# A change to a kernel

A Trainium2 kernel in Tile for eight cores. Each change is traced through the code before it is run; then its result is given, and at the end why.

## The inputs

From the reference program:

~~~python
kernel_name = 'mk_conv_preact_d2_conv_nchw192_r2_d7508c'
~~~

The reference program's inputs, by name, type and shape, before any split over the cores:

~~~text
x: bfloat16 [8, 96, 48, 48]
L0_conv_in_proj_w: bfloat16 [384, 96]
L0_conv_conv_w: bfloat16 [192, 1, 3, 3]
L0_conv_conv_b: bfloat16 [192]
L0_conv_x_proj_w: bfloat16 [4, 44, 192]
L0_conv_dt_w: bfloat16 [4, 192, 12]
L0_conv_dt_b: bfloat16 [4, 192]
L0_conv_A_logs: bfloat16 [768, 16]
L0_conv_Ds: bfloat16 [768]
L0_conv_ln_w: bfloat16 [192]
L0_conv_ln_b: bfloat16 [192]
L0_conv_out_proj_w: bfloat16 [96, 192]
L1_conv_w_qkv: bfloat16 [288, 96]
L1_conv_w_dw: bfloat16 [288, 1, 3, 3]
L1_conv_w_proj: bfloat16 [96, 96]
~~~

## The kernel

This version passes the check below.

~~~python
import numpy as np
import ml_dtypes
import concourse.bass as bass
from concourse import mybir
from concourse.kernels.custom_comms import mesh
BF = mybir.dt.bfloat16
F32 = mybir.dt.float32
ALU = mybir.AluOpType
AF = mybir.ActivationFunctionType
AX = mybir.AxisListType
NB = 8
C = 96
DI = 192
H = 48
W = 48
L = H * W
TS = L // 8
OWN = DI // 8
HD = 12
SCALE = HD ** -0.5
GROUPS = [list(range(8))]
ALL8 = ("core_a", "core_b", "hbm")
KBASE = {0: 0, 2: 24, 1: 64, 3: 88}
POOL_HC = (3, 8)
AT0 = 9.7
AT1 = 20.6
def input_shard_spec():
    return {
        "L0_conv_dt_w": (None, ALL8, None),
        "L0_conv_dt_b": (None, ALL8),
    }
def _tables():
    bf = ml_dtypes.bfloat16
    mask = np.zeros((8, 96, 2), np.float32)
    mask[1:, :, 0] = 1.0
    mask[:7, :, 1] = 1.0
    ohu = np.zeros((8, 96, 2, 64), np.float32)
    for r in range(8):
        for d in range(OWN):
            c = OWN * r + d
            ohu[r, c % 96, c // 96, d] = 1.0
            ohu[r, c % 96, c // 96, OWN + d] = 1.0
    sel = np.zeros((128, 3, 32), np.float32)
    for p in range(128):
        for g in range(3):
            sel[p, g, 8 * g + p // 16] = 1.0
    gavg = np.zeros((96, 96), np.float32)
    for a in range(96):
        for b in range(96):
            if a // 3 == b // 3:
                gavg[a, b] = 1.0 / 3.0
    nb = np.zeros((128, 128), np.float32)
    for p in range(128):
        for q in range(128):
            if p // 32 == q // 32 and p % 32 < 24 and q % 32 < 24 and (p % 32) // 12 == (q % 32) // 12:
                nb[p, q] = 1.0
    cen = np.zeros((96, 2, 2, 96), np.float32)
    for a in range(2):
        for o in range(2):
            cen[:, a, o, :] = -1.0 / DI
            if a == o:
                cen[:, a, o, :] += np.eye(96)
    seln = np.zeros((8, 96), np.float32)
    for h in range(8):
        seln[h, 12 * h:12 * h + 12] = 1.0
    return dict(mask=mask, ohu=ohu.astype(bf), sel=sel.astype(bf), gavg=gavg,
                nb=nb.astype(bf), cen=cen, seln=seln.astype(bf),
                ident=np.eye(128, dtype=np.float32).astype(bf))
def kernel(tc, ins, outs):
    nc = tc.nc
    out = outs[0]
    x = ins["x"]
    pid = nc.partition_id()
    tab = {k: nc.inline_tensor(v, name="tab_" + k) for k, v in _tables().items()}
    with (
        tc.sbuf_pool(name="wts", bufs=1) as wp,
        tc.sbuf_pool(name="big", bufs=1) as bp,
        tc.tile_pool(name="dram", bufs=2, space=bass.MemoryType.DRAM) as dp,
        tc.psum_pool(name="ps", bufs=1) as pp,
    ):
        def work():
            return pp.tile([128, 512], F32, name="wk", tag="wk", bufs=2)
        def load(name, shape, src, dt=BF, eng=None):
            t = wp.tile(shape, dt, name=name)
            (eng or nc.sync).dma_start(out=t[:], in_=src)
            return t
        xo = bp.tile([96, L], BF, name="xo", tag="xxall", bufs=2)
        nc.sync.dma_start(out=xo[:], in_=x[bass.ds(pid, 1), :, :, :].rearrange("o c h w -> c (o h w)"))
        xs = wp.tile([96, 8, 8, 48], BF, name="xs")
        xr = x[:, :, :, :].rearrange("b c h w -> c b h w")
        nc.scalar.dma_start(out=xs[:, :, 1:7, :], in_=xr[:, :, bass.ds(pid * 6, 6), :])
        nc.scalar.dma_start(out=xs[:, :, 0:1, :], in_=xr[:, :, bass.ds((pid * 6 + 47) % 48, 1), :])
        nc.scalar.dma_start(out=xs[:, :, 7:8, :], in_=xr[:, :, bass.ds((pid * 6 + 6) % 48, 1), :])
        gavg = load("gavg", [96, 96], tab["gavg"][:, :], F32)
        mask = load("mask", [96, 1, 2], tab["mask"][bass.ds(pid, 1), :, :].rearrange("o c m -> c o m"), F32)
        ident = load("ident", [128, 128], tab["ident"][:, :])
        inw = load("inw", [96, 4, 96], ins["L0_conv_in_proj_w"][:, :].rearrange("(a o) c -> o a c", a=4))
        cw = load("cw", [96, 2, 9], ins["L0_conv_conv_w"][:, :, :, :].rearrange("(a o) i u v -> o a (i u v)", a=2))
        cb16 = load("cb16", [96, 2], ins["L0_conv_conv_b"][:].rearrange("(a o) -> o a", a=2))
        xpw = ins["L0_conv_x_proj_w"]
        xpB = wp.tile([128, 192], BF, name="xpB")
        for i, k in enumerate((0, 2, 1, 3)):
            nc.gpsimd.dma_start(out=xpB[32 * i:32 * i + 32, :], in_=xpw[k, 12:44, :])
        xpd = load("xpd", [12, 4, 192], xpw[:, 0:12, :].rearrange("k r c -> r k c"), eng=nc.gpsimd)
        dtT = load("dtT", [12, 4, OWN], ins["L0_conv_dt_w"][:, :, :].rearrange("k d r -> r k d"), eng=nc.gpsimd)
        dtb16 = wp.tile([128, 1], BF, name="dtb16")
        nc.vector.memset(dtb16[:], 0.0)
        for k in range(4):
            nc.gpsimd.dma_start(out=dtb16[KBASE[k]:KBASE[k] + OWN, :], in_=ins["L0_conv_dt_b"][k, :].unsqueeze(1))
        al16 = wp.tile([128, 4, 3], BF, name="al16")
        alv = ins["L0_conv_A_logs"][:, :].rearrange("(k d) n -> k (d n)", k=4)
        for k in range(4):
            nc.gpsimd.dma_start(out=al16[:, k, :], in_=alv[k, bass.ds(pid * (OWN * 16), OWN * 16)].rearrange("(g p) -> p g", g=3))
        ds16 = wp.tile([96, 2, 4], BF, name="ds16")
        dsv = ins["L0_conv_Ds"][:].rearrange("(k a c) -> c a k", k=4, a=2)
        for a in range(2):
            nc.gpsimd.dma_start(out=ds16[:, a, :], in_=dsv[:, a, :])
        lnw16 = load("lnw16", [96, 2], ins["L0_conv_ln_w"][:].rearrange("(a c) -> c a", a=2), eng=nc.gpsimd)
        lnb16 = load("lnb16", [96, 2], ins["L0_conv_ln_b"][:].rearrange("(a c) -> c a", a=2), eng=nc.gpsimd)
        ohu = load("ohu", [96, 2, 64], tab["ohu"][bass.ds(pid, 1), :, :, :].rearrange("o c a m -> c (o a) m"))
        sel = load("sel", [128, 3, 32], tab["sel"][:, :, :])
        opw = load("opw", [96, 192], ins["L0_conv_out_proj_w"][:, :], eng=nc.gpsimd)
        wq = wp.tile([64, 96], BF, name="wq")
        dwq = wp.tile([64, 9], BF, name="dwq")
        nc.vector.memset(wq[:], 0.0)
        nc.vector.memset(dwq[:], 0.0)
        for i, r in enumerate((0, 12, 32)):
            nc.gpsimd.dma_start(out=wq[r:r + 12, :], in_=ins["L1_conv_w_qkv"][bass.ds(pid * 12 + 96 * i, 12), :])
            nc.gpsimd.dma_start(out=dwq[r:r + 12, :], in_=ins["L1_conv_w_dw"][:, :, :, :].rearrange("o i u v -> o (i u v)")[bass.ds(pid * 12 + 96 * i, 12), :])
        wpr = load("wpr", [96, 96], ins["L1_conv_w_proj"][:, :], eng=nc.gpsimd)
        nb = load("nb", [128, 128], tab["nb"][:, :])
        cen = load("cen", [96, 2, 2, 96], tab["cen"][:, :, :, :], F32)
        cenb = wp.tile([96, 2, 2, 96], BF, name="cenb")
        nc.vector.tensor_copy(cenb[:], cen[:])
        seln = load("seln", [8, 96], tab["seln"][:, :])
        def const(name, val, p=128):
            t = wp.tile([p, 1], F32, name=name)
            nc.vector.memset(t[:], val)
            return t
        eps5 = const("eps5", 1e-5)
        ln20 = const("ln20", 10.0 * float(np.log(2.0)))
        nshift = const("nshift", -SCALE)
        ones96 = wp.tile([96, 96], BF, name="ones96")
        nc.vector.memset(ones96[:], 1.0)
        def gn_coeffs(mv, ab, tagp):
            e2 = bp.tile([96, 2], F32, name="gne", tag="gne", bufs=2)
            nc.vector.tensor_mul(e2[:, 1:2], mv[:, 0:1], mv[:, 0:1])
            nc.vector.tensor_add(e2[:, 1:2], e2[:, 1:2], mv[:, 1:2])
            nc.vector.tensor_copy(e2[:, 0:1], mv[:, 0:1])
            ps = work()
            nc.tensor.matmul(ps[0:96, 0:2], gavg[:], e2[:], start=True, stop=True)
            g = bp.tile([96, 4], F32, name="gng", tag="gng", bufs=2)
            nc.vector.tensor_copy(g[:, 0:2], ps[0:96, 0:2])
            nc.vector.tensor_mul(g[:, 2:3], g[:, 0:1], g[:, 0:1])
            nc.vector.tensor_sub(g[:, 3:4], g[:, 1:2], g[:, 2:3])
            nc.scalar.activation(g[:, 3:4], g[:, 3:4], AF.Ln, bias=eps5[0:96, :])
            nc.scalar.activation(ab[:, 0:1], g[:, 3:4], AF.Exp, scale=-0.5)
            nc.vector.scalar_tensor_tensor(ab[:, 1:2], g[:, 0:1], -1.0, ab[:, 0:1], ALU.mult, ALU.mult)
        nc.scalar.preload_act_table_set("natural_log_exp_and_others")
        st = bp.tile([96, 5, 6], F32, name="st1")
        for i in range(5):
            nc.vector.bn_stats(st[:, i, :], xo[:, 512 * i:min(512 * i + 512, L)])
        mv1 = bp.tile([96, 2], F32, name="mv1")
        nc.vector.bn_aggr(mv1[:], st[:])
        ab1 = bp.tile([96, 2], F32, name="ab1")
        gn_coeffs(mv1, ab1, "x")
        abg = wp.tile([96, 8, 2], F32, name="abg")
        mesh.tile_mesh_allgather_device(tc, abg[:], ab1[:], "R P F -> S P R F", replica_groups=GROUPS, stream="y")
        abm = wp.tile([96, 2, 8, 2], F32, name="abm")
        for e in range(2):
            nc.vector.tensor_scalar_mul(abm[:, e, :, :], abg[:], mask[:, 0, e:e + 1])
        W1T = wp.tile([96, 9, 2, 96], BF, name="W1T")
        t9 = bp.tile([96, 2, 9, 96], BF, name="t9", tag="xxall", bufs=2)
        for a in range(2):
            nc.vector.tensor_tensor(
                t9[:, a, :, :], inw[:, a, :].unsqueeze(1).to_broadcast([96, 9, 96]),
                cw[:, a, :].unsqueeze(2).to_broadcast([96, 9, 96]), ALU.mult)
        def transposes(dst2d, srcs, copy_eng):
            n = len(srcs)
            for i0 in range(0, n, 8):
                m = min(8, n - i0)
                ps = pp.tile([128, 8, 128], BF, name="tp", tag="wk", bufs=2)
                wmax = 0
                for j in range(m):
                    s = srcs[i0 + j]
                    r, cc = s.shape[0], s.shape[1]
                    wmax = r
                    nc.tensor.transpose(ps[0:cc, j, 0:r], s, ident[0:r, 0:r])
                copy_eng(dst2d[:, i0 * wmax:(i0 + m) * wmax].rearrange("p (m r) -> p m r", m=m), ps[0:96, 0:m, 0:wmax])
        def acopy(o, i):
            nc.scalar.activation(o, i, AF.Copy)
        def vcopy(o, i):
            nc.vector.tensor_copy(o, i)
        transposes(W1T[:].rearrange("p t a o -> p (t a o)"), [t9[:, a, t, :] for t in range(9) for a in range(2)], acopy)
        WzT = wp.tile([96, 2, 96], BF, name="WzT")
        transposes(WzT[:].rearrange("p a o -> p (a o)"), [inw[:, 2 + a, :] for a in range(2)], vcopy)
        cb = wp.tile([96, 2], F32, name="cb")
        nc.vector.tensor_copy(cb[:], cb16[:])
        WBC = wp.tile([96, 2, 128], BF, name="WBC")
        transposes(WBC[:].rearrange("p a o -> p (a o)"), [xpB[:, 96 * a:96 * a + 96] for a in range(2)], vcopy)
        Wdt = wp.tile([96, 2, 2, 64], BF, name="Wdt")
        nc.vector.memset(Wdt[:], 0.0)
        psd = work()
        for a in range(2):
            for o in range(2):
                for j in range(2):
                    k = o + 2 * j
                    col = (a * 2 + o) * 48 + 24 * j
                    nc.tensor.matmul(psd[0:96, col:col + 24], xpd[:, k, 96 * a:96 * a + 96], dtT[:, k, :], start=True, stop=True)
        nc.vector.tensor_copy(Wdt[:, :, :, 0:48], psd[0:96, 0:192].rearrange("p (a o m) -> p a o m", a=2, o=2))
        dtb = wp.tile([128, 1], F32, name="dtb")
        nc.vector.tensor_copy(dtb[:], dtb16[:])
        Acol = wp.tile([128, 4, 3], F32, name="Acol")
        nc.scalar.activation(Acol[:], al16[:], AF.Exp)
        nc.vector.tensor_scalar_mul(Acol[:], Acol[:], -1.0)
        dsum = wp.tile([96, 2], F32, name="dsum")
        nc.vector.tensor_reduce(dsum[:], ds16[:], axis=AX.X, op=ALU.add)
        Wsk = wp.tile([96, 2, 32], BF, name="Wsk")
        nc.vector.memset(Wsk[:], 0.0)
        for a in range(2):
            nc.vector.tensor_scalar_mul(Wsk[:, a, 0:24], ohu[:, a, 0:24], dsum[:, a:a + 1])
        lnw = wp.tile([96, 2], F32, name="lnw")
        lnb = wp.tile([96, 2], F32, name="lnb")
        nc.vector.tensor_copy(lnw[:], lnw16[:])
        nc.vector.tensor_copy(lnb[:], lnb16[:])
        WoT = wp.tile([96, 2, 96], BF, name="WoT")
        transposes(WoT[:].rearrange("p a o -> p (a o)"), [opw[:, 96 * a:96 * a + 96] for a in range(2)], vcopy)
        WqT = wp.tile([96, 9, 64], BF, name="WqT")
        t9q = bp.tile([64, 9, 96], BF, name="t9q", tag="xxall", bufs=2)
        nc.vector.tensor_tensor(t9q[:], wq[:].unsqueeze(1).to_broadcast([64, 9, 96]),
                                dwq[:].unsqueeze(2).to_broadcast([64, 9, 96]), ALU.mult)
        transposes(WqT[:].rearrange("p t o -> p (t o)"), [t9q[:, t, :] for t in range(9)], vcopy)
        WpT = wp.tile([96, 96], BF, name="WpT")
        transposes(WpT[:], [wpr[:]], vcopy)
        xnp = [wp.tile([96, 8, 52], BF, name=f"xnp{i}") for i in range(2)]
        pad2 = [wp.tile([96, 50, 52], BF, name=f"pad2{i}") for i in range(1)]
        vaug = [wp.tile([128, 18, 32], BF, name=f"vaug{i}") for i in range(2)]
        nc.gpsimd.memset(pad2[0][:], 0.0)
        qq = wp.tile([64, L], BF, name="qq")
        kk = wp.tile([64, L], BF, name="kk")
        nc.vector.memset(qq[:], -1.0)
        nc.vector.memset(kk[:], 1.0)
        for i in range(2):
            nc.gpsimd.memset(xnp[i][:], 0.0)
            nc.gpsimd.memset(vaug[i][:], 0.0)
            nc.gpsimd.memset(vaug[i][:, :, 12:13], 1.0)
        units = []
        def at(t, fn, *args):
            units.append((t, len(units), fn, args))
        S = [dict() for _ in range(NB)]
        def stage1_x(b):
            xp = xnp[b % 2]
            nc.vector.tensor_scalar(xp[:, 1:7, 2:50], xs[:, b, 1:7, :], abg[:, b, 0:1], abg[:, b, 1:2], ALU.mult, ALU.add)
            nc.vector.tensor_scalar(xp[:, 0, 2:50], xs[:, b, 0, :], abm[:, 0, b, 0:1], abm[:, 0, b, 1:2], ALU.mult, ALU.add)
            nc.vector.tensor_scalar(xp[:, 7, 2:50], xs[:, b, 7, :], abm[:, 1, b, 0:1], abm[:, 1, b, 1:2], ALU.mult, ALU.add)
        def stage1(b):
            D = S[b]
            xp = xnp[b % 2]
            xxs = bp.tile([96, 2, 288], BF, name="xxs", tag="xxs", bufs=2)
            z1 = bp.tile([96, 2, 288], BF, name="z1", tag="z1", bufs=4)
            D["z1"], D["xxs"] = z1, xxs
            for a in range(2):
                ps = work()
                for t in range(9):
                    dy, dx = t // 3, t % 3
                    nc.tensor.matmul(ps[0:96, 0:288], W1T[:, t, a, :], xp[:, dy:dy + 6, 1 + dx:49 + dx], start=t == 0, stop=t == 8)
                nc.scalar.activation(xxs[:, a, :], ps[0:96, 0:288], AF.Gelu, bias=cb[:, a:a + 1])
            for a in range(2):
                ps = work()
                nc.tensor.matmul(ps[0:96, 0:288], WzT[:, a, :], xp[:, 1:7, 2:50], start=True, stop=True)
                nc.scalar.activation(z1[:, a, :], ps[0:96, 0:288], AF.Gelu)
        def stage1_cc(b):
            D = S[b]
            xxall = bp.tile([96, 8, 576], BF, name="xxall", tag="xxall", bufs=2)
            mesh.tile_mesh_allgather_device(tc, xxall[:], D["xxs"][:].rearrange("p a f -> p (a f)"), "R P F -> S P R F", replica_groups=GROUPS, stream="y")
            D["xxall"] = xxall
        def prep_mm(b, lo, hi, c):
            xxall = S[b]["xxall"]
            whv = xxall[:].rearrange("p t (a h w) -> p a w t h", a=2, h=6)
            ps = work()
            for a in range(2):
                nc.tensor.matmul(ps[0:64, 0:288], lo(a), xxall[:, c, 288 * a:288 * a + 288], start=a == 0, stop=a == 1)
                nc.tensor.matmul(ps[64:128, 0:288], hi(a), whv[:, a, 6 * c:6 * c + 6], start=a == 0, stop=a == 1)
            return ps
        def prep_delta(b, c):
            if c == 0:
                S[b]["delta"] = bp.tile([128, L], BF, name="delta", tag="delta", bufs=2)
            ps = prep_mm(b, lambda a: Wdt[:, a, 0, :], lambda a: Wdt[:, a, 1, :], c)
            nc.scalar.activation(S[b]["delta"][:, 288 * c:288 * c + 288], ps[:, 0:288], AF.Softplus, bias=dtb[:])
        def prep_bc(b, c):
            if c == 0:
                S[b]["bcd"] = dp.tile([128, L], BF, name="bcd")
            if c % 2 == 0:
                S[b]["bcs"] = bp.tile([128, 576], BF, name="bcs", tag="bcs", bufs=2)
            ps = prep_mm(b, lambda a: WBC[:, a, 0:64], lambda a: WBC[:, a, 64:128], c)
            nc.scalar.activation(S[b]["bcs"][:, 288 * (c % 2):288 * (c % 2) + 288], ps[:, 0:288], AF.Copy)
            if c % 2 == 1:
                nc.sync.dma_start(out=S[b]["bcd"][:, 288 * c - 288:288 * c + 288], in_=S[b]["bcs"][:])
        def prep_u(b, c):
            if c == 0:
                S[b]["du"] = bp.tile([128, L], BF, name="du", tag="du", bufs=2)
            ps = prep_mm(b, lambda a: ohu[:, a, :], lambda a: ohu[:, a, :], c)
            nc.scalar.activation(S[b]["du"][:, 288 * c:288 * c + 288], ps[:, 0:288], AF.Copy)
        def prep_du(b):
            nc.vector.tensor_tensor(S[b]["du"][:], S[b]["delta"][:], S[b]["du"][:], ALU.mult)
        BCOFF = {0: 0, 2: 32, 1: 64, 3: 96}
        ORD = (0, 2, 1, 3)
        def ymm(b, c, lhsT, rhs, first, last):
            g = c % 4
            nc.tensor.matmul(S[b]["y"][32 * g:32 * g + 32, c // 4, 0:288], lhsT, rhs, start=first, stop=last, tile_position=(0, 32 * g))
        def scan_skip(b):
            S[b]["y"] = pp.tile([128, 2, 512], F32, name="y", tag="y", bufs=1)
            for a in range(2):
                for c in range(8):
                    ymm(b, c, Wsk[:, a, :], S[b]["xxall"][:, c, 288 * a:288 * a + 288], a == 0, False)
        def scan_load(b, i):
            D = S[b]
            k, g = ORD[i // 3], i % 3
            if g == 0:
                o = BCOFF[k]
                D["B", k] = bp.tile([128, L], BF, name="Br", tag="Br", bufs=2)
                D["C", k] = bp.tile([128, L], BF, name="Cr", tag="Cr", bufs=2)
                nc.sync.dma_start(out=D["B", k][:], in_=D["bcd"][o:o + 16, :].unsqueeze(0).to_broadcast([8, 16, L]))
                nc.sync.dma_start(out=D["C", k][:], in_=D["bcd"][o + 16:o + 32, :].unsqueeze(0).to_broadcast([8, 16, L]))
            r0 = KBASE[k] + 8 * g
            D["dr", i] = bp.tile([128, L], BF, name="dr", tag="dr", bufs=2)
            D["ur", i] = bp.tile([128, L], BF, name="ur", tag="ur", bufs=2)
            nc.sync.dma_start(out=D["dr", i][:], in_=D["delta"][r0:r0 + 8, :].unsqueeze(1).to_broadcast([8, 16, L]))
            nc.sync.dma_start(out=D["ur", i][:], in_=D["du"][r0:r0 + 8, :].unsqueeze(1).to_broadcast([8, 16, L]))
        def scan_pre(b, i):
            D = S[b]
            k, g = ORD[i // 3], i % 3
            D["dA", i] = bp.tile([128, L], F32, name="dA", tag="dA", bufs=3)
            nc.scalar.activation(D["dA", i][:], D["dr", i][:], AF.Exp, scale=Acol[:, k, g:g + 1])
            D["dB", i] = bp.tile([128, L], BF, name="dB", tag="dB", bufs=3)
            nc.gpsimd.tensor_tensor(D["dB", i][:], D["ur", i][:], D["B", k][:], ALU.mult)
        def scan_tile(b, i):
            D = S[b]
            k, g = ORD[i // 3], i % 3
            dA, dB = D["dA", i], D["dB", i]
            h = bp.tile([128, L], BF, name="h", tag="h", bufs=3)
            if k < 2:
                nc.vector.tensor_tensor_scan(h[:], dA[:], dB[:], 0.0, ALU.mult, ALU.add)
            else:
                nc.vector.tensor_tensor_scan(h[:, ::-1], dA[:, ::-1], dB[:, ::-1], 0.0, ALU.mult, ALU.add)
            D["h", i] = h
        def scan_hc(b, i):
            D = S[b]
            k, g = ORD[i // 3], i % 3
            h = D["h", i]
            eng = nc.gpsimd if i in POOL_HC else nc.vector
            eng.tensor_tensor(h[:], h[:], D["C", k][:], ALU.mult)
        def scan_y(b, i):
            D = S[b]
            k, g = ORD[i // 3], i % 3
            h = D["h", i]
            hv = h[:].rearrange("p (w h) -> p h w", w=48)
            for c in range(8):
                rhs = h[:, 288 * c:288 * c + 288] if k % 2 == 0 else hv[:, 6 * c:6 * c + 6, :]
                ymm(b, c, sel[:, g, :], rhs, False, i == 11)
        def out_y(b):
            ysb = bp.tile([128, 2, 288], BF, name="ysb", tag="ysb", bufs=1)
            nc.vector.tensor_copy(ysb[:], S[b]["y"][:, :, 0:288])
            yd = dp.tile([8, OWN, 288], BF, name="yd")
            S[b]["yd"] = yd
            for a in range(4):
                nc.sync.dma_start(out=yd[:].rearrange("(e a) d f -> a d e f", a=4)[a], in_=ysb[32 * a:32 * a + 24, :, :])
        def out_cc(b):
            yr = dp.tile([8, OWN, 288], BF, name="yr")
            S[b]["yr"] = yr
            mesh.tile_mesh_alltoall_device(tc, yr[:].flatten(), S[b]["yd"][:].flatten(), "R (S c) -> S (R c)", replica_groups=GROUPS, stream="y")
        def mid_in(b):
            yin = bp.tile([96, 2, 288], BF, name="yin", tag="yin", bufs=1)
            nc.sync.dma_start(out=yin[:], in_=S[b]["yr"][:].rearrange("(a s) p f -> (s p) a f", a=2))
            S[b]["yin"] = yin
        def mid_cen(b):
            D = S[b]
            D["cy"] = bp.tile([96, 2, 288], BF, name="cy", tag="cy", bufs=1)
            D["csq"] = bp.tile([96, 2, 288], BF, name="csq", tag="csq", bufs=1)
            D["pc"] = []
            for o in range(2):
                ps = work()
                for a in range(2):
                    nc.tensor.matmul(ps[0:96, 0:288], cenb[:, a, o, :], D["yin"][:, a, :], start=a == 0, stop=a == 1)
                nc.scalar.activation(D["csq"][:, o, :], ps[0:96, 0:288], AF.Square)
                D["pc"].append(ps)
        def mid_cy(b):
            D = S[b]
            for o in range(2):
                nc.vector.tensor_copy(D["cy"][:, o, :], D["pc"][o][0:96, 0:288])
        def mid_var(b):
            D = S[b]
            ps = work()
            for a in range(2):
                nc.tensor.matmul(ps[0:96, 0:288], ones96[:], D["csq"][:, a, :], start=a == 0, stop=a == 1)
            var = bp.tile([96, 288], F32, name="var", tag="var", bufs=1)
            nc.scalar.activation(var[:], ps[0:96, 0:288], AF.Ln, scale=1.0 / DI, bias=eps5[0:96, :])
            D["rst"] = bp.tile([96, 288], BF, name="rst", tag="rst", bufs=1)
            nc.scalar.activation(D["rst"][:], var[:], AF.Exp, scale=-0.5)
        def mid_lt(b):
            D = S[b]
            t = bp.tile([96, 2, 288], BF, name="lt", tag="lt", bufs=1)
            D["lt"] = t
            nc.vector.tensor_tensor(t[:], D["cy"][:], D["rst"][:].unsqueeze(1).to_broadcast([96, 2, 288]), ALU.mult)
            for a in range(2):
                nc.vector.tensor_scalar(t[:, a, :], t[:, a, :], lnw[:, a:a + 1], lnb[:, a:a + 1], ALU.mult, ALU.add)
            nc.vector.tensor_mul(t[:], t[:], D["z1"][:])
        def mid_op(b):
            D = S[b]
            D["po"] = work()
            for a in range(2):
                nc.tensor.matmul(D["po"][0:96, 0:288], WoT[:, a, :], D["lt"][:, a, :], start=a == 0, stop=a == 1)
        def mid_x1(b):
            D = S[b]
            x1 = bp.tile([96, 288], F32, name="x1", tag="x1", bufs=2)
            D["x1"] = x1
            nc.vector.tensor_tensor(x1[:], D["po"][0:96, 0:288], xs[:, b, 1:7, :].rearrange("p h w -> p (h w)"), ALU.add)
            x1b = bp.tile([96, 300], BF, name="x1b", tag="x1b", bufs=1)
            D["x1b"] = x1b
            nc.vector.tensor_copy(x1b[:, 0:288], x1[:])
            st1b = bp.tile([96, 6], F32, name="st1b", tag="st1b", bufs=1)
            nc.vector.bn_stats(st1b[:], x1[:])
            nc.vector.tensor_copy(x1b[:, 288:294], st1b[:])
            nc.vector.tensor_tensor(x1b[:, 294:300], st1b[:], x1b[:, 288:294], ALU.subtract)
        def mid_cc(b):
            D = S[b]
            D["x1all"] = bp.tile([96, 8, 300], BF, name="x1all", tag="oall", bufs=1)
            mesh.tile_mesh_allgather_device(tc, D["x1all"][:], D["x1b"][:], "R P F -> S P R F", replica_groups=GROUPS, stream="y")
        def mid_st(b):
            D = S[b]
            x1all = D["x1all"]
            mv = bp.tile([96, 2], F32, name="mv", tag="mv", bufs=1)
            st2 = bp.tile([96, 8, 6], F32, name="st2", tag="st2", bufs=1)
            nc.vector.tensor_tensor(st2[:], x1all[:, :, 288:294], x1all[:, :, 294:300], ALU.add)
            nc.vector.bn_aggr(mv[:], st2[:])
            e2 = bp.tile([96, 2], F32, name="gne", tag="gne", bufs=2)
            nc.vector.tensor_copy(e2[:, 0:1], mv[:, 0:1])
            nc.vector.scalar_tensor_tensor(e2[:, 1:2], mv[:, 0:1], mv[:, 0:1], mv[:, 1:2], ALU.mult, ALU.add)
            D["pg"] = work()
            nc.tensor.matmul(D["pg"][0:96, 0:2], gavg[:], e2[:], start=True, stop=True)
        def mid_g(b):
            D = S[b]
            g = bp.tile([96, 4], F32, name="gng", tag="gng", bufs=2)
            nc.vector.tensor_copy(g[:, 0:2], D["pg"][0:96, 0:2])
            nc.vector.scalar_tensor_tensor(g[:, 2:3], g[:, 0:1], -1.0, g[:, 0:1], ALU.mult, ALU.mult)
            nc.vector.tensor_add(g[:, 3:4], g[:, 1:2], g[:, 2:3])
            ab = bp.tile([96, 2], F32, name="ab2", tag="ab2", bufs=2)
            D["ab"], D["g"] = ab, g
            nc.scalar.activation(g[:, 3:4], g[:, 3:4], AF.Ln, bias=eps5[0:96, :])
            nc.scalar.activation(ab[:, 0:1], g[:, 3:4], AF.Exp, scale=-0.5)
        def mid_pad(b):
            D = S[b]
            ab = D["ab"]
            nc.vector.scalar_tensor_tensor(ab[:, 1:2], D["g"][:, 0:1], -1.0, ab[:, 0:1], ALU.mult, ALU.mult)
            nc.vector.tensor_scalar(
                pad2[0][:, 1:49, 2:50].rearrange("p (t h) w -> p t h w", t=8),
                D["x1all"][:, :, 0:288].rearrange("p t (h w) -> p t h w", h=6),
                ab[:, 0:1], ab[:, 1:2], ALU.mult, ALU.add)
        def mid_conv(b, hh, o, tts):
            D = S[b]
            key = ("qkr", "vr")[o]
            if hh == 0 and tts[0] == 0:
                D[key] = bp.tile([128, 576], BF, name=key, tag=key, bufs=1)
            if tts[0] == 0:
                D["pcv"] = work()
            ps = D["pcv"]
            for tt in tts:
                dy, dx = tt // 3, tt % 3
                for g in range(4):
                    r0 = 12 * g + 6 * hh
                    nc.tensor.matmul(ps[32 * g:32 * g + 32, 0:288], WqT[:, tt, 32 * o:32 * o + 32], pad2[0][:, r0 + dy:r0 + dy + 6, 1 + dx:49 + dx],
                                     start=tt == 0, stop=tt == 8, tile_position=(0, 32 * g))
            if tts[-1] == 8:
                nc.scalar.activation(D[key][:, 288 * hh:288 * hh + 288], ps[:, 0:288], AF.Copy)
        def mid_sq(b):
            D = S[b]
            D["sq"] = bp.tile([128, 576], BF, name="sq", tag="sq", bufs=1)
            nc.vector.tensor_mul(D["sq"][:], D["qkr"][:], D["qkr"][:])
        def mid_nb(b):
            D = S[b]
            D["pn"] = []
            for hh in range(2):
                ps = work()
                nc.tensor.matmul(ps[:, 0:288], nb[:], D["sq"][:, 288 * hh:288 * hh + 288], start=True, stop=True)
                D["pn"].append(ps)
        def mid_max(b):
            D = S[b]
            ss = bp.tile([128, 576], F32, name="ss", tag="ss", bufs=1)
            for hh in range(2):
                nc.vector.tensor_scalar_max(ss[:, 288 * hh:288 * hh + 288], D["pn"][hh][:, 0:288], 1e-24)
            nc.scalar.activation(ss[:], ss[:], AF.Ln, scale=float(2 ** 20))
            D["rs"] = bp.tile([128, 576], BF, name="rs", tag="rs", bufs=1)
            nc.scalar.activation(D["rs"][:], ss[:], AF.Exp, scale=-0.5, bias=ln20[:])
        def mid_qkn(b):
            D = S[b]
            qkn = bp.tile([128, 576], BF, name="qkn", tag="qkn", bufs=1)
            nc.vector.tensor_mul(qkn[:], D["qkr"][:], D["rs"][:])
            qkd = dp.tile([128, 576], BF, name="qkd")
            D["qkd"] = qkd
            nc.sync.dma_start(out=qkd[:], in_=qkn[:])
        def mid_ld(b):
            qkv4 = S[b]["qkd"][:].rearrange("(g c) f -> c g f", g=4)
            for r in (0, 32):
                nc.sync.dma_start(out=kk[r:r + 12, 0:2048].rearrange("p (g f) -> p g f", g=4), in_=qkv4[12:24, :, 0:512])
                nc.sync.dma_start(out=qq[r:r + 12, :].rearrange("p (g f) -> p g f", g=4), in_=qkv4[0:12, :, :])
                nc.sync.dma_start(out=kk[r:r + 12, 2048:2304].rearrange("p (g f) -> p g f", g=4), in_=qkv4[12:24, :, 512:576])
        def mid_vt(b):
            D = S[b]
            vr = D["vr"]
            psv = pp.tile([128, 5, 4, 32], BF, name="psv", tag="wk", bufs=2)
            D["psv"] = psv
            for i in range(4):
                nc.tensor.transpose(psv[:, i, :, :].rearrange("p g c -> p (g c)"), vr[:, 128 * i:128 * i + 128], ident[:])
            nc.tensor.transpose(psv[0:64, 4, :, :].rearrange("p g c -> p (g c)"), vr[:, 512:576], ident[:])
            nc.tensor.transpose(psv[64:128, 4, :, :].rearrange("p g c -> p (g c)"), vr[:, 512:576], ident[:])
        def mid_va(b):
            D = S[b]
            psv, va = D["psv"], vaug[b % 2]
            nc.vector.tensor_copy(va[:, 0:16, 0:12].rearrange("p (g i) c -> p g i c", i=4), psv[:, 0:4, :, 0:12].rearrange("p i g c -> p g i c"))
            for e in range(2):
                nc.vector.tensor_copy(va[64 * e:64 * e + 64, 16:18, 0:12], psv[64 * e:64 * e + 64, 4, e::2, 0:12])
            D["va"] = va
        def s_mm(b, s, r, mt, q0, w, o=0):
            D = S[b]
            nc.tensor.matmul(s[:, o:o + w], kk[32 * r:32 * r + 13, 128 * mt:128 * mt + 128], qq[32 * r:32 * r + 13, q0:q0 + w],
                             start=True, stop=True, tile_position=(32 * r, 0))
        def s_exp(s):
            e = bp.tile([128, 512], BF, name="e", tag="e", bufs=4)
            nc.scalar.activation(e[:], s[:], AF.Exp, scale=SCALE)
            return e
        def s_tile():
            return pp.tile([128, 512], F32, name="s", tag="s", bufs=3)
        PAIRS = [(0, mt, c) for mt in range(18) for c in (0, 2)] + [(1, m0, 0) for m0 in range(0, 18, 4)]
        def attn_s(b, j, r):
            kind, m0, c0 = PAIRS[j]
            if kind == 0:
                s = s_tile()
                s_mm(b, s, r, m0, 512 * (c0 + r), 512)
            else:
                if m0 + 2 * r >= 18:
                    return
                s = s_tile()
                for i in range(2):
                    s_mm(b, s, r, m0 + 2 * r + i, 2048, 256, 256 * i)
            S[b]["s", j, r] = s
        def attn_e(b, j, r):
            if ("s", j, r) in S[b]:
                S[b]["e", j, r] = s_exp(S[b]["s", j, r])
        def attn_av(b, j):
            D = S[b]
            kind, m0, c0 = PAIRS[j]
            if j == 0:
                D["avd"] = dp.tile([13, L], BF, name="avd")
            if m0 == 0 and c0 == 0:
                D["av"] = pp.tile([128, 512], F32, name="av", tag="av", bufs=1)
            av, va = D["av"], D["va"]
            for r in range(2):
                if ("e", j, r) not in D:
                    continue
                e = D["e", j, r]
                if kind == 0:
                    c = c0 + r
                    for g in range(4):
                        nc.tensor.matmul(av[32 * g:32 * g + 32, 128 * c:128 * c + 128], va[:, m0, :], e[:, 128 * g:128 * g + 128],
                                         start=m0 == 0 and c == 0, stop=m0 == 17 and c == 3, tile_position=(0, 32 * g))
                else:
                    for i in range(2):
                        m = m0 + 2 * r + i
                        for g in range(4):
                            nc.tensor.matmul(av[32 * g:32 * g + 32, 0:64], va[:, m, :], e[:, 256 * i + 64 * g:256 * i + 64 * g + 64],
                                             start=m == 0, stop=m == 17, tile_position=(0, 32 * g))
        def attn_out(b, kind):
            D = S[b]
            avs = bp.tile([128, 512], BF, name="avs", tag="avs", bufs=2)
            w = (512, 64)[kind]
            nc.scalar.activation(avs[:, 0:w], D["av"][:, 0:w], AF.Copy)
            for g in range(4):
                if kind == 0:
                    nc.sync.dma_start(out=D["avd"][:, 0:2048].rearrange("p (c g f) -> p g c f", c=4, g=4)[:, g],
                                      in_=avs[32 * g:32 * g + 13, :].rearrange("p (c f) -> p c f", c=4))
                else:
                    nc.sync.dma_start(out=D["avd"][:, 2048 + 64 * g:2112 + 64 * g], in_=avs[32 * g:32 * g + 13, 0:64])
        def fin_cc(b):
            D = S[b]
            D["avr"] = dp.tile([104, 288], BF, name="avr")
            mesh.tile_mesh_alltoall_device(tc, D["avr"][:], D["avd"][:], "R p (S f) -> S (R p) f", replica_groups=GROUPS, stream="a")
        def fin_in(b):
            D = S[b]
            D["ai"] = bp.tile([96, 288], BF, name="ai", tag="ai", bufs=1)
            D["den"] = bp.tile([8, 288], BF, name="den", tag="den", bufs=1)
            av3 = D["avr"][:].rearrange("(r p) f -> r p f", r=8)
            nc.sync.dma_start(out=D["den"][:], in_=av3[:, 12, :])
            nc.sync.dma_start(out=D["ai"][:], in_=av3[:, 0:12, :])
        def fin_rd(b):
            D = S[b]
            rd = bp.tile([8, 288], F32, name="rd", tag="rd", bufs=1)
            nc.scalar.activation(rd[:], D["den"][:], AF.Ln)
            rdb = bp.tile([8, 288], BF, name="rdb", tag="rdb", bufs=1)
            nc.scalar.activation(rdb[:], rd[:], AF.Exp, scale=-1.0)
            D["pf"] = work()
            nc.tensor.matmul(D["pf"][0:96, 0:288], seln[:], rdb[:], start=True, stop=True)
        def fin_ao(b):
            D = S[b]
            D["ao"] = bp.tile([96, 288], BF, name="ao", tag="ao", bufs=1)
            nc.vector.tensor_tensor(D["ao"][:], D["ai"][:], D["pf"][0:96, 0:288], ALU.mult)
        def fin_pr(b):
            D = S[b]
            D["pp"] = work()
            nc.tensor.matmul(D["pp"][0:96, 0:288], WpT[:], D["ao"][:], start=True, stop=True)
        def fin_ob(b):
            D = S[b]
            D["ob"] = bp.tile([96, 288], BF, name="ob", tag="ob", bufs=1)
            nc.vector.tensor_tensor(D["ob"][:], D["pp"][0:96, 0:288], D["x1"][:], ALU.add)
        def fin_og(b):
            D = S[b]
            D["oall"] = bp.tile([96, 8, 288], BF, name="oall", tag="oall", bufs=1)
            mesh.tile_mesh_allgather_device(tc, D["oall"][:], D["ob"][:], "R P F -> S P R F", replica_groups=GROUPS, stream="a")
        def fin_st(b):
            nc.sync.dma_start(out=out[b, :, :, :].rearrange("c h w -> c (h w)"), in_=S[b]["oall"][:].rearrange("p t f -> p (t f)"))
        def nle():
            nc.scalar.preload_act_table_set("natural_log_exp_and_others")
        UB = (1.8, 1.95, 2.1, 2.25, 2.4, 3.4, 3.5, 3.6, 4.0, 4.15, 4.3, 4.45, 4.6, 5.1, 5.25, 5.4)
        def attn_times():
            load = [(0.2, 8.8), (2.6, 0.6), (3.1, 0.75), (4.92, 0.3), (6.0, 0.3), (6.4, 0.3), (6.8, 0.3), (7.2, 0.3), (7.92, 1.3), (8.7, 0.7), (10.4, 0.7)]
            load += [(float(i), 2.1) for i in range(12)]
            load += [(p, 0.3) for p in UB]
            load = sorted([(p if p >= AT0 - 0.01 else p + 12.0, w) for p, w in load])
            n = len(PAIRS)
            total = sum(w for p, w in load if p <= AT1) + n * 0.97
            rate = total / (AT1 - AT0)
            res, used, j = [], 0.0, 0
            steps = 440
            for i in range(steps):
                ph = AT0 + (AT1 - AT0) * (i + 1) / steps
                while j < len(load) and load[j][0] <= ph:
                    used += load[j][1]
                    j += 1
                if len(res) < n and used + 0.97 <= rate * (ph - AT0) + 0.5:
                    res.append(ph)
                    used += 0.97
            while len(res) < n:
                res.append(AT1)
            return res
        times = attn_times()
        for b in range(NB):
            t = 12.0 * b
            at(t - 24.08, stage1_x, b)
            at(t - 23.80, stage1, b)
            at(t - 23.79, stage1_cc, b)
            for c in range(8):
                at(t - 11.78, prep_delta, b, c)
            at(t - 11.77, nle)
            for c in range(8):
                at(t - 12.0 + UB[2 * c], prep_u, b, c)
                at(t - 12.0 + UB[2 * c + 1], prep_bc, b, c)
            at(t - 6.08, prep_du, b)
            at(t + 1.0, scan_skip, b)
            for i in range(12):
                at(t + i - 3, scan_load, b, i)
                at(t + i - 2, scan_pre, b, i)
                at(t + i, scan_tile, b, i)
                at(t + i + 0.75, scan_hc, b, i)
                at(t + i + (1.6 if i in POOL_HC else 1.05), scan_y, b, i)
            m = t + 12.0
            at(m + 0.9, out_y, b)
            at(m + 1.6, out_cc, b)
            at(m + 1.9, mid_in, b)
            at(m + 2.6, mid_cen, b)
            at(m + 2.9, mid_cy, b)
            at(m + 3.1, mid_var, b)
            at(m + 3.72, mid_lt, b)
            at(m + 3.85, mid_op, b)
            at(m + 3.92, mid_x1, b)
            at(m + 4.1, mid_cc, b)
            at(m + 4.72, mid_st, b)
            at(m + 4.92, mid_g, b)
            at(m + 5.72, mid_pad, b)
            for n, (o, hh) in enumerate(((0, 0), (0, 1), (1, 0), (1, 1))):
                for q in range(3):
                    at(m + 5.9 + 0.4 * n + 0.12 * q, mid_conv, b, hh, o, (3 * q, 3 * q + 1, 3 * q + 2))
            at(m + 6.92, mid_sq, b)
            at(m + 7.55, mid_nb, b)
            at(m + 7.92, mid_max, b)
            at(m + 8.1, mid_vt, b)
            at(m + 8.72, mid_qkn, b)
            at(m + 8.92, mid_va, b)
            at(m + 9.0, mid_ld, b)
            at(m + times[0] - 0.2, attn_s, b, 0, 0)
            at(m + times[0] - 0.2, attn_s, b, 0, 1)
            for j, tt in enumerate(times):
                for r in range(2):
                    if j + 1 < len(PAIRS):
                        at(m + tt, attn_s, b, j + 1, r)
                    at(m + tt, attn_e, b, j, r)
                at(m + tt, attn_av, b, j)
                if j in (35, len(PAIRS) - 1):
                    at(m + tt, attn_out, b, int(j > 35))
            f = m + AT1 - 8.6
            at(f + 9.4, fin_cc, b)
            at(f + 9.7, fin_in, b)
            at(f + 10.4, fin_rd, b)
            at(f + 10.92, fin_ao, b)
            at(f + 11.1, fin_pr, b)
            at(f + 11.72, fin_ob, b)
            at(f + 11.9, fin_og, b)
            at(f + 12.5, fin_st, b)
        ET = mybir.EngineType
        with tc.manual_schedule(engines={ET.PE, ET.Activation, ET.DVE, ET.Pool, ET.SP}):
            for t, _, fn, args in sorted(units, key=lambda u: (u[0], u[1])):
                fn(*args)
~~~

## The check

Each version is built for the chip and then run in the instruction-level simulator with its race detector on. The run must end, and the outputs must be finite and agree with the reference within bounds. A version can fail by a data race, a semaphore race, a deadlock, NaN or inf, wrong values, a read of memory that it has not written, or a refusal by the build. The simulator fills memory that was never written with NaN and refuses most reads of bytes that still belong to an earlier tile. Tile gives a tile its slot at its first write; tiles of one tag take their slots in the order in which the code first writes them, while other ready work may be reordered; a deadlock over slots is found when the kernel is built.

## Change 1, to the kernel above

~~~diff
--- before.py
+++ after.py
@@ -22,8 +22,8 @@
 ALL8 = ("core_a", "core_b", "hbm")
 KBASE = {0: 0, 2: 24, 1: 64, 3: 88}
 POOL_HC = (3, 8)
-AT0 = 9.7
-AT1 = 20.6
+AT0 = 11.0
+AT1 = 21.9
 def input_shard_spec():
     return {
         "L0_conv_dt_w": (None, ALL8, None),
@@ -253,6 +253,13 @@
             nc.vector.tensor_scalar(xp[:, 1:7, 2:50], xs[:, b, 1:7, :], abg[:, b, 0:1], abg[:, b, 1:2], ALU.mult, ALU.add)
             nc.vector.tensor_scalar(xp[:, 0, 2:50], xs[:, b, 0, :], abm[:, 0, b, 0:1], abm[:, 0, b, 1:2], ALU.mult, ALU.add)
             nc.vector.tensor_scalar(xp[:, 7, 2:50], xs[:, b, 7, :], abm[:, 1, b, 0:1], abm[:, 1, b, 1:2], ALU.mult, ALU.add)
+        def stage1_cv(b, a, tts):
+            D = S[b]
+            if tts[0] == 0:
+                D["cv", a] = work()
+            for t in tts:
+                dy, dx = t // 3, t % 3
+                nc.tensor.matmul(D["cv", a][0:96, 0:288], W1T[:, t, a, :], xnp[b % 2][:, dy:dy + 6, 1 + dx:49 + dx], start=t == 0, stop=t == 8)
         def stage1(b):
             D = S[b]
             xp = xnp[b % 2]
@@ -260,11 +267,7 @@
             z1 = bp.tile([96, 2, 288], BF, name="z1", tag="z1", bufs=4)
             D["z1"], D["xxs"] = z1, xxs
             for a in range(2):
-                ps = work()
-                for t in range(9):
-                    dy, dx = t // 3, t % 3
-                    nc.tensor.matmul(ps[0:96, 0:288], W1T[:, t, a, :], xp[:, dy:dy + 6, 1 + dx:49 + dx], start=t == 0, stop=t == 8)
-                nc.scalar.activation(xxs[:, a, :], ps[0:96, 0:288], AF.Gelu, bias=cb[:, a:a + 1])
+                nc.scalar.activation(xxs[:, a, :], D["cv", a][0:96, 0:288], AF.Gelu, bias=cb[:, a:a + 1])
             for a in range(2):
                 ps = work()
                 nc.tensor.matmul(ps[0:96, 0:288], WzT[:, a, :], xp[:, 1:7, 2:50], start=True, stop=True)
@@ -287,20 +290,27 @@
                 S[b]["delta"] = bp.tile([128, L], BF, name="delta", tag="delta", bufs=2)
             ps = prep_mm(b, lambda a: Wdt[:, a, 0, :], lambda a: Wdt[:, a, 1, :], c)
             nc.scalar.activation(S[b]["delta"][:, 288 * c:288 * c + 288], ps[:, 0:288], AF.Softplus, bias=dtb[:])
-        def prep_bc(b, c):
+        def prep_ubm(b, n):
+            if n % 2 == 0:
+                ps = prep_mm(b, lambda a: ohu[:, a, :], lambda a: ohu[:, a, :], n // 2)
+            else:
+                ps = prep_mm(b, lambda a: WBC[:, a, 0:64], lambda a: WBC[:, a, 64:128], n // 2)
+            S[b]["ub", n] = ps
+        def prep_ube(b, n):
+            D = S[b]
+            ps, c = D["ub", n], n // 2
+            if n % 2 == 0:
+                if c == 0:
+                    D["du"] = bp.tile([128, L], BF, name="du", tag="du", bufs=2)
+                nc.scalar.activation(D["du"][:, 288 * c:288 * c + 288], ps[:, 0:288], AF.Copy)
+                return
             if c == 0:
-                S[b]["bcd"] = dp.tile([128, L], BF, name="bcd")
+                D["bcd"] = dp.tile([128, L], BF, name="bcd")
             if c % 2 == 0:
-                S[b]["bcs"] = bp.tile([128, 576], BF, name="bcs", tag="bcs", bufs=2)
-            ps = prep_mm(b, lambda a: WBC[:, a, 0:64], lambda a: WBC[:, a, 64:128], c)
-            nc.scalar.activation(S[b]["bcs"][:, 288 * (c % 2):288 * (c % 2) + 288], ps[:, 0:288], AF.Copy)
+                D["bcs"] = bp.tile([128, 576], BF, name="bcs", tag="bcs", bufs=2)
+            nc.scalar.activation(D["bcs"][:, 288 * (c % 2):288 * (c % 2) + 288], ps[:, 0:288], AF.Copy)
             if c % 2 == 1:
-                nc.sync.dma_start(out=S[b]["bcd"][:, 288 * c - 288:288 * c + 288], in_=S[b]["bcs"][:])
-        def prep_u(b, c):
-            if c == 0:
-                S[b]["du"] = bp.tile([128, L], BF, name="du", tag="du", bufs=2)
-            ps = prep_mm(b, lambda a: ohu[:, a, :], lambda a: ohu[:, a, :], c)
-            nc.scalar.activation(S[b]["du"][:, 288 * c:288 * c + 288], ps[:, 0:288], AF.Copy)
+                nc.sync.dma_start(out=D["bcd"][:, 288 * c - 288:288 * c + 288], in_=D["bcs"][:])
         def prep_du(b):
             nc.vector.tensor_tensor(S[b]["du"][:], S[b]["delta"][:], S[b]["du"][:], ALU.mult)
         BCOFF = {0: 0, 2: 32, 1: 64, 3: 96}
@@ -382,17 +392,23 @@
                 ps = work()
                 for a in range(2):
                     nc.tensor.matmul(ps[0:96, 0:288], cenb[:, a, o, :], D["yin"][:, a, :], start=a == 0, stop=a == 1)
-                nc.scalar.activation(D["csq"][:, o, :], ps[0:96, 0:288], AF.Square)
                 D["pc"].append(ps)
+        def mid_csq(b):
+            D = S[b]
+            for o in range(2):
+                nc.scalar.activation(D["csq"][:, o, :], D["pc"][o][0:96, 0:288], AF.Square)
         def mid_cy(b):
             D = S[b]
             for o in range(2):
                 nc.vector.tensor_copy(D["cy"][:, o, :], D["pc"][o][0:96, 0:288])
         def mid_var(b):
             D = S[b]
-            ps = work()
+            D["pv"] = ps = work()
             for a in range(2):
                 nc.tensor.matmul(ps[0:96, 0:288], ones96[:], D["csq"][:, a, :], start=a == 0, stop=a == 1)
+        def mid_rst(b):
+            D = S[b]
+            ps = D["pv"]
             var = bp.tile([96, 288], F32, name="var", tag="var", bufs=1)
             nc.scalar.activation(var[:], ps[0:96, 0:288], AF.Ln, scale=1.0 / DI, bias=eps5[0:96, :])
             D["rst"] = bp.tile([96, 288], BF, name="rst", tag="rst", bufs=1)
@@ -412,7 +428,7 @@
                 nc.tensor.matmul(D["po"][0:96, 0:288], WoT[:, a, :], D["lt"][:, a, :], start=a == 0, stop=a == 1)
         def mid_x1(b):
             D = S[b]
-            x1 = bp.tile([96, 288], F32, name="x1", tag="x1", bufs=2)
+            x1 = bp.tile([96, 288], F32, name="x1", tag="x1", bufs=3)
             D["x1"] = x1
             nc.vector.tensor_tensor(x1[:], D["po"][0:96, 0:288], xs[:, b, 1:7, :].rearrange("p h w -> p (h w)"), ALU.add)
             x1b = bp.tile([96, 300], BF, name="x1b", tag="x1b", bufs=1)
@@ -462,16 +478,18 @@
             if hh == 0 and tts[0] == 0:
                 D[key] = bp.tile([128, 576], BF, name=key, tag=key, bufs=1)
             if tts[0] == 0:
-                D["pcv"] = work()
-            ps = D["pcv"]
+                D["pcv", o, hh] = work()
+            ps = D["pcv", o, hh]
             for tt in tts:
                 dy, dx = tt // 3, tt % 3
                 for g in range(4):
                     r0 = 12 * g + 6 * hh
                     nc.tensor.matmul(ps[32 * g:32 * g + 32, 0:288], WqT[:, tt, 32 * o:32 * o + 32], pad2[0][:, r0 + dy:r0 + dy + 6, 1 + dx:49 + dx],
                                      start=tt == 0, stop=tt == 8, tile_position=(0, 32 * g))
-            if tts[-1] == 8:
-                nc.scalar.activation(D[key][:, 288 * hh:288 * hh + 288], ps[:, 0:288], AF.Copy)
+        def mid_cve(b, hh, o):
+            D = S[b]
+            key = ("qkr", "vr")[o]
+            nc.scalar.activation(D[key][:, 288 * hh:288 * hh + 288], D["pcv", o, hh][:, 0:288], AF.Copy)
         def mid_sq(b):
             D = S[b]
             D["sq"] = bp.tile([128, 576], BF, name="sq", tag="sq", bufs=1)
@@ -619,9 +637,9 @@
             nc.sync.dma_start(out=out[b, :, :, :].rearrange("c h w -> c (h w)"), in_=S[b]["oall"][:].rearrange("p t f -> p (t f)"))
         def nle():
             nc.scalar.preload_act_table_set("natural_log_exp_and_others")
-        UB = (1.8, 1.95, 2.1, 2.25, 2.4, 3.4, 3.5, 3.6, 4.0, 4.15, 4.3, 4.45, 4.6, 5.1, 5.25, 5.4)
+        UB = (2.1, 2.25, 2.4, 2.55, 2.7, 2.85, 3.0, 3.15, 3.3, 4.4, 4.55, 5.3, 5.45, 5.6, 6.25, 6.4)
         def attn_times():
-            load = [(0.2, 8.8), (2.6, 0.6), (3.1, 0.75), (4.92, 0.3), (6.0, 0.3), (6.4, 0.3), (6.8, 0.3), (7.2, 0.3), (7.92, 1.3), (8.7, 0.7), (10.4, 0.7)]
+            load = [(0.2, 9.5), (3.75, 0.6), (4.25, 0.75), (5.92, 0.3), (7.35, 0.3), (7.75, 0.3), (8.15, 0.3), (8.55, 0.3), (8.92, 1.3), (9.9, 0.6), (10.4, 0.7)]
             load += [(float(i), 2.1) for i in range(12)]
             load += [(p, 0.3) for p in UB]
             load = sorted([(p if p >= AT0 - 0.01 else p + 12.0, w) for p, w in load])
@@ -644,16 +662,19 @@
         times = attn_times()
         for b in range(NB):
             t = 12.0 * b
-            at(t - 24.08, stage1_x, b)
+            at(t - 25.08, stage1_x, b)
+            for a in range(2):
+                for q in range(3):
+                    at(t - 24.25 + 0.25 * a + 0.08 * q, stage1_cv, b, a, (3 * q, 3 * q + 1, 3 * q + 2))
             at(t - 23.80, stage1, b)
             at(t - 23.79, stage1_cc, b)
             for c in range(8):
                 at(t - 11.78, prep_delta, b, c)
             at(t - 11.77, nle)
-            for c in range(8):
-                at(t - 12.0 + UB[2 * c], prep_u, b, c)
-                at(t - 12.0 + UB[2 * c + 1], prep_bc, b, c)
-            at(t - 6.08, prep_du, b)
+            for n in range(16):
+                at(t - 12.2 + UB[n], prep_ubm, b, n)
+                at(t - 12.0 + UB[n], prep_ube, b, n)
+            at(t - 5.08, prep_du, b)
             at(t + 1.0, scan_skip, b)
             for i in range(12):
                 at(t + i - 3, scan_load, b, i)
@@ -665,26 +686,29 @@
             at(m + 0.9, out_y, b)
             at(m + 1.6, out_cc, b)
             at(m + 1.9, mid_in, b)
-            at(m + 2.6, mid_cen, b)
-            at(m + 2.9, mid_cy, b)
-            at(m + 3.1, mid_var, b)
-            at(m + 3.72, mid_lt, b)
-            at(m + 3.85, mid_op, b)
-            at(m + 3.92, mid_x1, b)
-            at(m + 4.1, mid_cc, b)
-            at(m + 4.72, mid_st, b)
-            at(m + 4.92, mid_g, b)
-            at(m + 5.72, mid_pad, b)
+            at(m + 3.6, mid_cen, b)
+            at(m + 3.75, mid_csq, b)
+            at(m + 3.9, mid_cy, b)
+            at(m + 4.1, mid_var, b)
+            at(m + 4.25, mid_rst, b)
+            at(m + 4.72, mid_lt, b)
+            at(m + 4.85, mid_op, b)
+            at(m + 4.92, mid_x1, b)
+            at(m + 5.1, mid_cc, b)
+            at(m + 5.72, mid_st, b)
+            at(m + 5.92, mid_g, b)
+            at(m + 6.72, mid_pad, b)
             for n, (o, hh) in enumerate(((0, 0), (0, 1), (1, 0), (1, 1))):
                 for q in range(3):
-                    at(m + 5.9 + 0.4 * n + 0.12 * q, mid_conv, b, hh, o, (3 * q, 3 * q + 1, 3 * q + 2))
-            at(m + 6.92, mid_sq, b)
-            at(m + 7.55, mid_nb, b)
-            at(m + 7.92, mid_max, b)
-            at(m + 8.1, mid_vt, b)
-            at(m + 8.72, mid_qkn, b)
-            at(m + 8.92, mid_va, b)
-            at(m + 9.0, mid_ld, b)
+                    at(m + 6.9 + 0.4 * n + 0.12 * q, mid_conv, b, hh, o, (3 * q, 3 * q + 1, 3 * q + 2))
+                at(m + 6.9 + 0.4 * n + 0.45, mid_cve, b, hh, o)
+            at(m + 7.92, mid_sq, b)
+            at(m + 8.55, mid_nb, b)
+            at(m + 8.92, mid_max, b)
+            at(m + 9.1, mid_vt, b)
+            at(m + 9.72, mid_qkn, b)
+            at(m + 9.92, mid_va, b)
+            at(m + 10.0, mid_ld, b)
             at(m + times[0] - 0.2, attn_s, b, 0, 0)
             at(m + times[0] - 0.2, attn_s, b, 0, 1)
             for j, tt in enumerate(times):
@@ -695,15 +719,14 @@
                 at(m + tt, attn_av, b, j)
                 if j in (35, len(PAIRS) - 1):
                     at(m + tt, attn_out, b, int(j > 35))
-            f = m + AT1 - 8.6
-            at(f + 9.4, fin_cc, b)
-            at(f + 9.7, fin_in, b)
-            at(f + 10.4, fin_rd, b)
-            at(f + 10.92, fin_ao, b)
-            at(f + 11.1, fin_pr, b)
-            at(f + 11.72, fin_ob, b)
-            at(f + 11.9, fin_og, b)
-            at(f + 12.5, fin_st, b)
+            at(m + AT1 + 0.7, fin_cc, b)
+            at(m + AT1 + 1.0, fin_in, b)
+            at(m + 34.3, fin_rd, b)
+            at(m + 34.92, fin_ao, b)
+            at(m + 35.1, fin_pr, b)
+            at(m + 35.72, fin_ob, b)
+            at(m + 35.9, fin_og, b)
+            at(m + 36.5, fin_st, b)
         ET = mybir.EngineType
         with tc.manual_schedule(engines={ET.PE, ET.Activation, ET.DVE, ET.Pool, ET.SP}):
             for t, _, fn, args in sorted(units, key=lambda u: (u[0], u[1])):
~~~

### Trace

Step 1. Hunks, in order.
- `AT0`/`AT1` move to 11.0/21.9.
- `stage1_cv` takes the nine-tap conv out of `stage1` (PE, tag `wk`, 2 banks, reads `W1T` and `xnp`).
- `prep_u`/`prep_bc` become `prep_ubm` (PE) and `prep_ube` (ACT, SP), touching `wk`, `du`, `bcs`, `bcd`.
- `mid_cen` loses its Square to `mid_csq`, and `mid_var` loses its ACT part to `mid_rst`.
- `x1` goes from `bufs=2` to `bufs=3`.
- `mid_conv` stores under `D["pcv", o, hh]`, and `mid_cve` evacuates.
- `UB`, `load` and the schedule lines shift most mid units by +1.0; `fin_rd` onwards moves to m+34.3.

Step 2. `stage1_cv`. Does every read find its writer? `stage1_x` is at t-25.08 and the conv pieces at -24.25, -24.17, -24.09 (a=0) and -24.0, -23.92, -23.84 (a=1). `stage1` at -23.80 reads `D["cv", a]`, which `if tts[0] == 0` set. `start=t == 0, stop=t == 8` still brackets nine taps in one bank. `xnp[b % 2]` is rewritten for b+2 only 24 units later. Both names are defined in time.

Step 3. Can the two `wk` banks deadlock? Phases modulo 12, first write to last read:
- `pf` 10.3–10.92, `pp` 11.1–11.72.
- cv0 11.75–12.2, cv1 0.0–0.2; the z tiles follow the two Gelus inside `stage1`.
- `prep_delta` at 0.22, each evacuated at once.
- ub n: 0 is 1.9–2.1, 1 is 2.05–2.25, 2 is 2.2–2.4, and so on to 8 at 3.1–3.3. At most two are open.
- `mid_cen` 3.6–3.9 opens two after ub8 closed.
- `mid_var` 4.1–4.25 overlaps only ub9 (4.2–4.4); ub10 opens at 4.35, after `mid_rst`.
- `po` 4.85–4.92; ub11–13 are 5.1–5.3, 5.25–5.45, 5.4–5.6; `pg` 5.72–5.92; ub14 and 15 are 6.05–6.25 and 6.2–6.4.
- conv n: 6.9–7.35, 7.3–7.75, 7.7–8.15, 8.1–8.55.

One tie remains: `mid_nb` at m+8.55 and the last `mid_cve` at 6.9+1.2+0.45. If rounding puts `mid_nb` first, its second bank waits for an ACT copy that depends only on conv matmuls already ahead on PE. ACT does not wait for `mid_nb` there. No cycle.

Step 4. `prep_ube`. n=1 creates `bcd` and `bcs`; n=3 fills the second half and issues the DMA for columns 0 to 575. n=15 (c=7) writes 1728 to 2303 at t-5.6, ahead of `scan_load` at t-3. `du` is created at n=0 and complete at n=14; `prep_du` at t-5.08 follows both. `ohu` and `WBC` operands are unchanged. PSUM is read by ACT, which the engine may do.

Step 5. `mid_*`. `mid_csq` 3.75 writes `csq` before `mid_var` 4.1 reads it. `mid_cy` 3.9 reads the same banks as `mid_csq`, on another engine; the tile tracking serializes accesses to one bank by two engines. `D["pv"]` is set in `mid_var` and read in `mid_rst`; `rst` is ready before `mid_lt` 4.72. `qkr` is complete at 7.75, `mid_sq` at 7.92; `vr` is complete at 8.55, `mid_vt` at 9.1.

Step 6. Lifetimes. `x1` is written at m+4.92 and read in `fin_ob` at m+35.72. Writes fall at 4.92, 16.92, 28.92, 40.92, so three slots are needed and three are given. `z1`: t-23.8 to t+16.72, with four writes by then and the fifth at t+24.2. `kk`/`qq`: rewritten at m+22.0, after attention ends at m+21.9; the first `attn_s` is no earlier than m+10.8, after `mid_ld` at 10.0.

Step 7. `ai` has one slot. `fin_in` for b+1 is at m+34.9, `fin_ao` for b at m+34.92. SP therefore stalls on the DMA into `ai` until DVE runs `fin_ao`. Does `fin_ao` need a later SP instruction? It needs `pf` from `fin_rd` at 34.3 and the earlier DVE work; nothing written after 34.9 on SP feeds it. A stall, not a cycle. `den` is free since 34.3. On stream "a", `fin_cc` of b+1 (m+34.6) now precedes `fin_og` of b (m+35.9), identically on every core; the internals of the mesh helper are not printed.

Step 8. SBUF space. The third `x1` slot adds 288×4 = 1152 bytes, and this kernel is crowded, so the sum is taken in bytes per partition, each slot padded to 32.

`wp`: `xs` 6144, `W1T` 3456, `pad2` 5216, `qq`+`kk` 9216, `vaug` 2304, `xnp` 1664, `xpd` 1536, `cen` 1536, `WqT` 1152, `inw` and `cenb` 768 each, `WBC` and `Wdt` 512 each. These make 34784. `gavg`, `xpB`, `opw`, `WzT`, `WoT` at 384 give 1920; `ident`, `ohu`, `nb` 768; `dtT`, `sel`, `wq`, `wpr`, `seln`, `ones96`, `WpT` 1344; `abm`, `Wsk` 256; `abg`, `cw`, `Acol` 192; sixteen 32-byte slots (`mask`, `cb16`, `dtb16`, `al16`, `ds16`, `lnw16`, `lnb16`, `dwq`, three constants, `cb`, `dtb`, `dsum`, `lnw`, `lnb`) 512. Total 39776.

`bp`: `xxall` 18432, `xxs` 2304, `z1` 4608, `delta` 9216, `bcs` 2304, `du` 9216, `Br`/`Cr`/`dr`/`ur` 36864, `dA` 27648, `dB` 13824, `h` 13824: 138240. `ysb`, `yin`, `cy`, `csq`, `var`, `lt` 6912; `rst` 576; `x1` 3456; `x1b` 608; `oall` 4800; `qkr`+`vr` 2304; `sq`, `rs`, `qkn` 3456; `ss` 2304; `e` 4096; `avs` 2048; `ai`, `den`, `rdb`, `ao`, `ob` 2880; `rd` 1152; the small statistics tiles 640. Total 173472.

Sum: 213248. The Trainium skill, in "SBUF — State Buffer", gives 224 KiB per partition on trn2 less a 16 KiB descriptor carveout, so about 208 KiB, which is 212992 bytes. The total is at least 256 bytes over. With `bufs=2` the sum was 212096 and fitted with under 900 to spare, fewer than the 1152 added.

Step 9. How firm is that? Without the 32-byte padding the sum falls by 668 to 212580 and would fit, so the verdict hangs on the padding and on the round limit. The padding is documented for SBUF slots, and any SBUF the mesh helper takes only worsens the total.

Step 10. Weighing. Data flow, PSUM banks and queue order close; the SP stall on `ai` is a lesser deadlock risk. The fault expected first is the allocator finding no room for the third `x1` slot, a refusal when the kernel is built.

Verdict before the run: the build refuses it (chance of passing: 30 in 100).

### Result

The version was refused by the build.

~~~text
ValueError: Not enough space for pool "big" with 169.40625 kb per partition, max_allocated=0 in MemoryType.SB. There was 169 kb per partition left
Pool allocated at kernel.py:85
~~~

## Trying a fix

Step 8 found this refusal. Its `bp` total, 173472 bytes, is the message's 169.40625 kb for pool "big". The 169 kb left is 173056, so the pool is 416 bytes over through `bufs=3` on `x1`. Three lifetimes need that slot, so `rd` shares the equal-sized `var` slot instead.

~~~diff
--- before.py
+++ after.py
@@ -612,5 +612,5 @@
         def fin_rd(b):
             D = S[b]
-            rd = bp.tile([8, 288], F32, name="rd", tag="rd", bufs=1)
+            rd = bp.tile([8, 288], F32, name="rd", tag="var", bufs=1)
             nc.scalar.activation(rd[:], D["den"][:], AF.Ln)
             rdb = bp.tile([8, 288], BF, name="rdb", tag="rdb", bufs=1)
~~~

The shared tag removes 1152 bytes, leaving 172320, the size before the change and 736 below the limit. Both tiles are written by an ACT Ln and read by the next ACT Exp of the same unit, so neither is held across the other. The hidden risks are the SP wait on `ai`, the tie at `mid_nb`, and an unseen ordering fault in the moved collectives; none shows a cycle in the printed order, so a pass is favoured. Chance of passing: 77 in 100.

The patched version passed the check.

The run confirms that sharing one slot between `rd` and `var` cures the refusal while keeping the third `x1` slot; it was not run on a chip. It adds only an order that ACT already keeps. "416 bytes over" takes the printed 169 kb as exact: it is 173472 less 173056. Likewise "736 below the limit" is 173056 less 172320.

## Why change 1 failed

The rule is capacity: both SBUF pools, each slot padded to 32 bytes, must fit the usable partition. The limit comes from the SBUF page of the Trainium skill, the refusal from the message. Before the change the two `x1` slots left 736 bytes spare, fewer than a third slot takes. The later `fin_ob` does call for that slot: writes recur every 12 units and the read comes 30.8 units after its own.

On a chip. The build refuses this version, so no program exists and nothing reaches a chip.

The trace in hindsight. The forecast was right, and step 8 decided it: its sums for both pools hold on recounting.

Step 9's doubt is settled. Of the 668 bytes of padding, 224 lie in `big`, and the message's figure contains them. The other 444 lie in `wts`; without them `big` would have fitted, so the refusal bears them out too.

Step 3 leaves out `psv`, also on `wk` (9.1 to 9.92), between `mid_nb` and `pf`. The stall on `ai` in step 7, which step 10 weighs as a lesser deadlock risk, and the tie at `mid_nb` in step 3 are both kept in the patched version, which passed, so no deadlock arose there. The mesh helper's insides remain unprinted.

To carry over. When a change raises `bufs` in a nearly full SBUF, add up every pool in bytes with slots padded to 32 and compare with the usable partition, and look for a tile of disjoint lifetime that can share a slot. A shared slot takes the size of the larger tile, so the saving is the smaller one; equal sizes, as here, are not required.
